# A change to a kernel

A Trainium2 kernel in Tile. Each change is traced through the code before it is run; then its result is given, and at the end why.

## The kernel

This version passes the check below. Parts that the changes do not touch are left out, as marked.

~~~python
import heapq
import math
from contextlib import ExitStack
import numpy as np
import concourse.bass as bass
import concourse.tile as tile
from concourse import mybir
from concourse._compat import with_exitstack
from concourse.masks import make_identity
F32 = mybir.dt.float32
I32 = mybir.dt.int32
I16 = mybir.dt.int16
AF = mybir.ActivationFunctionType
ALU = mybir.AluOpType
AX = mybir.AxisListType
PSUM = bass.MemoryType.PSUM
DRAM = bass.MemoryType.DRAM
P = 128
HOP = 512
H, DH = 8, 64
NF = 256
LUT = 4096
NC4 = HOP // P
EPS = 1e-5
SHARE = dict(rows=5.0, copy=2.5, norm=11.0, turn=0.7, rotary=4.2, scores=6.4, exps=1.5, head=3.5,
             pair=0.8, gate=3.5, silu=0.8, group=7.0, affine=5.0)
TIMES = dict(rows=3, copy=5, norm=2, turn=4, rotary=4, scores=4, exps=1, head=8, pair=4, gate=1,
             silu=1, group=1, affine=1)
WHOLE = sum(SHARE[k] * TIMES[k] for k in SHARE)
RING = 8
UNITS = 32
SLOT = 24
HALF = SLOT // 2
STARTS = (0, 2, 4, *range(6, 35))
AFF = -985.0
SLACK, PATIENT, QUICK = 800.0, 18000, (2, 32)
FROM, TO, LEAD, NARROW = -900.0, -899.0, 8.0, 2
NT = 3
TWO_PI32 = float(np.float32(2.0 * np.pi))
ANG = TWO_PI32 / LUT
PI32 = TWO_PI32 / 2.0
TO_IDX = float(np.float32(LUT / (2.0 * np.pi)))
RSQRT_SEED = 0x5F3759DF
DMA_NS = 500.0
class Plan:
    WAIT = 300.0
    LAND = 2500.0
    OWN = 0.8
    def __init__(self):
        self.ops = []
        self.other = {}
        self.wait = []
        self.slack = self.WAIT
    def add(self, key, eng, dur, fn, r=(), w=(), other=None):
        if other:
            self.other[len(self.ops)] = other
        self.wait.append(self.slack)
        self.ops.append((key, eng, dur, fn, tuple(r), tuple(w)))
    def named(self, name):
        return {x for o in self.ops for x in (*o[4], *o[5]) if x[0] == name}
# ... lines 61 to 77 left out
    def emit(self):
        ops = self.ops
        after = [[] for _ in ops]
# ... lines 81 to 110 left out
        while left:
# ... lines 112 to 137 left out
            for j in after[i]:
                same = ops[j][1] == e and e != "SP"
                at[j] = max(at[j], end + (0.0 if same else self.wait[i]))
                count[j] -= 1
                if count[j] == 0:
# ... lines 143 to 145 left out
def tile_audio_tower(ctx: ExitStack, tc: tile.TileContext, t: dict, out: bass.AP):
    nc = tc.nc
    n_seq, S = t["frames"].shape[0], t["frames"].shape[3]
    STEP = (S - 1) // NT
    N = S - STEP * (NT - 1)
    assert STEP + 1 == N <= P
    ROW0 = [i * STEP for i in range(NT)]
    N_X, N_IX, N_TRIG, N_HOT, N_PA = 2, 5, 5, 4, 4
    const = ctx.enter_context(tc.tile_pool(name="const", bufs=1))
    psum = ctx.enter_context(tc.tile_pool(name="psum", bufs=1, space=PSUM))
    dram = ctx.enter_context(tc.tile_pool(name="dram", bufs=1, space=DRAM))
    ident = const.tile([P, P], F32, name="ident")
    make_identity(nc, ident)
    xT_d = dram.tile([P, NC4, n_seq * S], F32, name="xT_d")
    sums_d = dram.tile([NF // UNITS, 2, n_seq, UNITS, S], F32, name="sums_d")
    f_d = dram.tile([NF // UNITS, P, 2, NC4, UNITS], F32, name="f_d")
    wv_d = dram.tile([NC4, P, HOP], F32, name="wv_d")
    h_d = dram.tile([n_seq, S, HOP], F32, name="h_d")
    class Buffers:
        def __init__(self, name, pool, psum, n_rows=2):
# ... lines 166 to 170 left out
            def sb(key, *shape):
                return pool.tile([P, *shape], F32, name=f"{name}_{key}")
# ... lines 173 to 182 left out
            self.xnT = sb("xnT", NC4, S)
# ... lines 184 to 201 left out
            self.st = sb("st", NT, nc.vector.BN_STATS_DIM)
# ... lines 203 to 207 left out
        def k(self, key, *i):
            return (self.name, key, *i)
        def banks(self, *i):
            return [self.k("W", x) for x in i]
        def every(self, key, n):
            return [self.k(key, x) for x in range(n)]
        def load(self, plan, key, src, r=()):
            i = self.n_ring % self.n_rows
            self.n_ring += 1
            plan.add(key, "SP", DMA_NS, lambda: nc.sync.dma_start(self.ring[i], src), r,
                     (self.k("ring", i),))
            return i
    def copy(plan, key, eng, n, dst, src, r, w):
        if eng == "ACT":
            plan.add(key, eng, 220 + 0.833 * n, lambda: nc.scalar.copy(dst, src), r, w)
        else:
            plan.add(key, eng, 160 + 1.042 * n, lambda: nc.vector.tensor_copy(dst, src), r, w,
                     (220 + 0.833 * n, lambda: nc.scalar.copy(dst, src)))
    def rsqrt(plan, key, val, r, u, kv, kr, ku, early):
        def seed():
            nc.vector.tensor_scalar(
                u.bitcast(I32), val.bitcast(I32), 1, None, ALU.logical_shift_right
            )
            nc.vector.tensor_scalar(
                r.bitcast(I32), u.bitcast(I32), -1.0, float(RSQRT_SEED), ALU.mult, ALU.add
            )
        def newton():
            for _ in range(3):
                nc.vector.scalar_tensor_tensor(u, r, -0.5, r, ALU.mult, ALU.mult)
                nc.vector.tensor_tensor(u, u, val, ALU.mult)
                nc.vector.scalar_tensor_tensor(r, u, 1.5, r, ALU.add, ALU.mult)
        def patient():
            for _ in range(3):
                nc.gpsimd.tensor_tensor(u, r, r, ALU.mult)
                nc.gpsimd.tensor_tensor(u, u, val, ALU.mult)
                nc.gpsimd.tensor_scalar(u, u, -0.5, 1.5, ALU.mult, ALU.add)
                nc.gpsimd.tensor_tensor(r, r, u, ALU.mult)
# ... lines 245 to 251 left out
            def stats(i=i):
                nc.vector.bn_stats(x.st[:N, i, :], x.h[:N, i, :])
                nc.vector.bn_aggr(x.mv[:N, i, :], x.st[:N, i, :])
# ... lines 255 to 271 left out
    def transposed(plan, key, x):
        for c in range(NC4):
            def go(c=c):
                for i in range(NT):
                    nc.tensor.transpose(
                        x.W[:, c, ROW0[i] : ROW0[i] + N], x.h[:N, i, c * P : (c + 1) * P],
                        ident[:N, :N],
                    )
            plan.add(key, "PE", 400, go, x.rows_of, x.banks(c))
    def rows(plan, key, x, lhsT, src, r, order=range(NT), src_r=(), banks=(0, 1, 2)):
        for c in range(NC4):
            k = x.load(plan, key, src[c], src_r)
            for to, i in zip(banks, order):
                plan.add(
                    key, "PE", 970,
                    lambda c=c, i=i, k=k, to=to: nc.tensor.matmul(
                        x.W[:N, to, :], lhsT[:, c, ROW0[i] : ROW0[i] + N], x.ring[k],
                        start=(c == 0), stop=(c == NC4 - 1)
                    ),
                    (*r, x.k("ring", k)), x.banks(to),
                )
    def columns(plan, key, x, bank, src, y=None):
        y = y or x
        k = x.load(plan, key, src)
        w = x.ring[k].rearrange("p (c n) -> p c n", n=P)
        for c in range(NC4):
            plan.add(
                key, "PE", 600,
                lambda c=c: nc.tensor.matmul(y.W[:, bank, :S], w[:, c, :], x.xnT[:, c, :],
                                             start=(c == 0), stop=(c == NC4 - 1)),
                (x.k("xnT"), x.k("ring", k)), y.banks(bank),
            )
    def attention(plan, keys, sq, x, eng, swap_m=None, early=False, quick=False):
        done = [0.0]
        plan.slack = plan.WAIT if early else SLACK
        def step(stage=None):
            if stage:
                done[0] += SHARE[stage]
            return keys(done[0] / WHOLE)
        def residual(key, load):
            for i in range(NT):
                f0 = 1 if i and not load else 0
                d, s = h_d[sq, ROW0[i] + f0 : ROW0[i] + N, :], x.h[f0:N, i, :]
                if load:
                    plan.add(key, "SP", DMA_NS, lambda d=d, s=s: nc.sync.dma_start(s, d),
                             (("h_d", sq),), x.rows_of)
                else:
                    plan.add(key, "SP", DMA_NS, lambda d=d, s=s: nc.sync.dma_start(d, s),
                             x.rows_of, (("h_d", sq),))
        hs, probs, room, us = x.rows_of, x.probs, x.room, x.every("u", 2)
# ... lines 322 to 366 left out
                def go(i=i, b=b, y=y):
                    for a in range(2):
                        nc.tensor.matmul(
                            y.W[:N, b + a, :S], qk[a * DH : a * DH + DH, 0, ROW0[i] : ROW0[i] + N],
                            qk[a * DH : a * DH + DH, 1, :], start=True, stop=True)
# ... lines 372 to 386 left out
        key = step("exps")
        for a0 in (0, H // 2):
            def exps(a0=a0):
                if eng == "DVE":
                    nc.scalar.activation(x.prob[:N, a0 : a0 + H // 2], x.prob[:N, a0 : a0 + H // 2],
                                         AF.Exp)
                for a in range(a0, a0 + H // 2):
                    for i in range(NT if eng == "ACT" else 0):
                        nc.scalar.activation(x.prob[:N, a, i, :], x.prob[:N, a, i, :], AF.Exp,
                                             accum_out=x.sm[:N, i, a : a + 1])
                if a0:
                    nc.scalar.activation(x.lu[:1, 0:1], x.lu[:1, 0:1], AF.Silu)
# ... lines 399 to 408 left out
        for hd in range(H):
            key = step("head")
            a, d = hd, hd % 2
            y, y3 = x.sets[-1 - hd % len(x.sets)], x.sets[hd // 2 % len(x.sets)]
            plan.add(key, "SP", DMA_NS,
                     lambda hd=hd, d=d: nc.sync.dma_start(x.dec[d], t["decay"][hd]),
                     (), (us[d],))
            for jj in range(NT):
                j = NT - 1 - jj
                def go(a=a, jj=jj, j=j, y=y):
                    for i in range(NT):
                        nc.tensor.transpose(
                            y.W[:N, jj, ROW0[i] : ROW0[i] + N],
                            x.prob[:N, a, i, ROW0[j] : ROW0[j] + N], ident[:N, :N],
                        )
                plan.add(key, "PE", 400, go, (probs[a],), y.banks(jj))
            def decayed(a=a, d=d, y=y):
                window = x.dec[d][:N].rearrange("p (a s) -> p a s", a=1)
                w3 = bass.AP(
                    tensor=window.tensor, offset=window.offset,
                    ap=[list(window.ap[0]), [STEP, NT], [1, S]],
                )
                nc.vector.tensor_tensor(x.prob[:N, a], y.W[:N, :NT, :S], w3, ALU.mult)
            plan.add(key, "DVE", 1150, decayed, (us[d], *y.banks(0, 1, 2)),
                     (probs[a],))
            if hd % 2 == 0:
                continue
            for jj in range(NT):
                def go(g=hd // 2, jj=jj, y3=y3):
                    for b in range(2):
                        nc.tensor.matmul(
                            y3.W[b * DH : (b + 1) * DH, 3, :S],
                            x.v[:N, jj, g, b * DH : (b + 1) * DH],
                            x.prob[:N, 2 * g + b, jj, :], start=(jj == 0), stop=(jj == NT - 1))
                plan.add(key, "PE", 650, go, (*probs[hd - 1 : hd + 1], hs[hd // 2]), y3.banks(3))
            plan.add(step("pair"), "DVE", 550,
                     lambda g=hd // 2, y3=y3: nc.vector.tensor_copy(x.yT[:, g, :], y3.W[:, 3, :S]),
                     y3.banks(3), (hs[hd // 2],),
                     (450, lambda g=hd // 2, y3=y3: nc.scalar.copy(x.yT[:, g, :], y3.W[:, 3, :S])))
        key = step("gate")
# ... lines 449 to 451 left out
        plan.add(step("silu"), "ACT", 1270,
                 lambda y=y: nc.scalar.activation(x.u, y.W[:, :, :S], AF.Silu),
                 y.banks(0, 1, 2, 3), us)
        key = step("group")
        def tables():
            nc.sync.dma_start(x.of_head, t["of_head"])
            nc.sync.dma_start(x.head_w, t["head_w"])
        plan.add(key, "SP", 2 * DMA_NS, tables, (), (room[2],))
        if eng == "ACT":
            plan.add(key, "ACT", 1300,
                     lambda: nc.scalar.activation(x.sqT, x.yT, AF.Square), hs, room[:2])
        else:
            plan.add(key, "DVE", 1460,
                     lambda: nc.vector.tensor_tensor(x.sqT, x.yT, x.yT, ALU.mult), hs, room[:2],
                     (1240, lambda: nc.scalar.activation(x.sqT, x.yT, AF.Square)))
        for i in range(NT):
            def sums(i=i):
                for c in range(NC4):
                    nc.tensor.matmul(x.W[:N, 0, i * H : (i + 1) * H],
                                     x.sqT[:, c, ROW0[i] : ROW0[i] + N], x.of_head[:, c, :],
                                     start=(c == 0), stop=(c == NC4 - 1))
            plan.add(key, "PE", 820, sums, room, x.banks(0))
        def variance():
            f = lambda tl: tl[:N].rearrange("p i h -> p (i h)")
            nc.vector.scalar_tensor_tensor(f(x.gv), f(x.sm), EPS, f(x.sm), ALU.mult, ALU.mult)
            nc.vector.scalar_tensor_tensor(
                f(x.gv), x.W[:N, 0, : NT * H], 1.0 / DH, f(x.gv), ALU.mult, ALU.add)
# ... lines 479 to 481 left out
        def factors():
            for i in range(NT):
                nc.tensor.transpose(x.W[:H, 1, ROW0[i] : ROW0[i] + N], x.gr[:N, i, :], ident[:N, :N])
        plan.add(step("turn"), "PE", 400, factors, (x.k("gr"),), x.banks(1))
        plan.add(step(), "DVE", 500,
                 lambda: nc.vector.tensor_copy(x.rT, x.W[:H, 1, :S]), x.banks(1), (room[1],))
        key = step("turn")
        for c in range(NC4):
            plan.add(key, "PE", 610,
                     lambda c=c: nc.tensor.matmul(x.W[:, c, :S], x.head_w[:, c, :], x.rT,
                                                  start=True, stop=True),
                     room[1:], x.banks(c))
        key = step("affine")
        plan.add(key, "DVE", 1460,
                 lambda: nc.vector.tensor_tensor(x.sqT, x.yT, x.W[:, :, :S], ALU.mult),
                 (*hs, *x.banks(0, 1, 2, 3)), room[:2])
        residual(step(), True)
        for c in range(NC4):
            plan.add(key, "DVE", 530,
                     lambda c=c: nc.vector.scalar_tensor_tensor(
                         x.u[:, c, :], x.sqT[:, c, :], gnb[:, c : c + 1], x.u[:, c, :],
                         ALU.add, ALU.mult),
                     room[:2], us)
        rows(plan, step("rows"), x, x.u, t["wo"], us)
        plan.add(step("copy"), "DVE", 1760,
                 lambda: nc.vector.tensor_tensor(x.h[:N], x.h[:N], W3, ALU.add),
                 x.banks(0, 1, 2), hs)
        residual(step(), False)
        layernorm(plan, step("norm"), x, early or quick)
        transposed(plan, step("turn"), x)
        key = step("copy")
        copy(plan, key, eng, NC4 * S, x.u, x.W[:, :, :S], x.banks(0, 1, 2, 3), us)
        plan.add(key, "SP", DMA_NS,
                 lambda: nc.sync.dma_start(xT_d[:, :, sq * S : (sq + 1) * S], x.u),
                 us, (("xT_d", sq),))
    def output(plan, key, sq, x, second=False):
        plan.slack = SLACK
        room, hs, sums, us = x.room, x.rows_of, x.u, x.every("u", 2)
        hres, h, order = x.hres, x.h, (0, 1, 2)
        if second:
            wide = x.wide[:, 3 * NT * S : 3 * NT * S + 2 * NT * HOP]
            hres, h = (wide[:, i * NT * HOP : (i + 1) * NT * HOP].rearrange("p (i d) -> p i d", d=HOP)
                       for i in range(2))
            sums, us, room, hs, order = x.xnT, [x.k("xnT")], x.probs[3:5], x.probs[4:7], (3, 0, 1)
        plan.add(key, "SP", 1, lambda: None, (), us)
        for b in range(NF // UNITS):
            m, r0 = b * UNITS // P, b * UNITS % P
            plan.add(key, "SP", DMA_NS,
                     lambda m=m, r0=r0, b=b: nc.sync.dma_start(
                         sums[r0 : r0 + UNITS, 2 * m : 2 * m + 2, :],
                         sums_d[b, :, sq].rearrange("k n s -> n k s")),
                     (("sums_d", sq, b), *us), (x.k("sums", sq, b),))
        for i in range(NT):
            plan.add(
                key, "SP", DMA_NS,
                lambda i=i: nc.sync.dma_start(
                    hres[:N, i, :], h_d[sq, ROW0[i] : ROW0[i] + N, :]),
                (("h_d", sq),), room,
            )
        rows(plan, key, x, sums, t["proj"],
             (*us, *(x.k("sums", sq, b) for b in range(NF // UNITS))), banks=order)
        for j, n in ((0, 3),) if not second else ((0, 1), (1, 2)):
            plan.add(key, "ACT", 220 + 427 * n,
                     lambda j=j, n=n: nc.scalar.activation(
                         h[:N, j : j + n], x.W[:N, order[j] : order[j] + n, :], AF.Silu),
                     x.banks(*order[j : j + n]), hs)
        plan.add(key, "DVE", 1760,
                 lambda: nc.vector.tensor_tensor(h[:N], h[:N], hres[:N], ALU.add),
                 room, hs)
        for i in range(NT):
            f0 = 1 if i else 0
            plan.add(
                key, "SP", DMA_NS,
                lambda i=i, f0=f0: nc.sync.dma_start(
                    out[sq, ROW0[i] + f0 : ROW0[i] + N, :], h[f0:N, i, :]),
                hs, (("out", sq, i),),
            )
    pools = {}
    now = {}
    used = {}
    def new(name, i, shape, dt=F32, bufs=1, pool="work"):
        now[name, i] = pools[pool].tile(shape, dt, tag=name, name=name, bufs=bufs)
        return now[name, i]
    def place(name, bufs):
        used[name] = used.get(name, -1) + 1
        return used[name] % bufs
    def every(i):
        return [("ix", i, z) for z in range(SLOT)]
    def ffn_round(plan, k0, blk, ring):
        plan.slack = plan.WAIT
        r, sq0 = len(ring), ring[0]
        n_banks = -(-r // 4)
        inside = [min(4, r - 4 * bk) for bk in range(n_banks)]
        spread = {1: 4, 2: 2, 3: 1, 4: 1}
        full = SLOT if r > 1 else 4 * N_HOT
        sizes = [full, 8, 4, 4] if not k0 else [full]
        slots, room = [[]], sizes[-1]
        for c in range(NC4):
            for n in range(UNITS):
                b0 = 0
                while b0 < r:
                    if not room:
                        slots.append([])
                        sizes = sizes[: max(1, len(sizes) - 1)]
                        room = sizes[-1]
                    nb = min(room, r - b0)
                    slots[-1].append((n, c, b0, nb, sizes[-1] - room))
                    b0 += nb
                    room -= nb
        banks, hot, xs, fs = {}, {}, {}, {}
        key = k0
        for parts in slots:
            first, last = parts is slots[0], parts is slots[-1]
            L = sum(o[3] for o in parts)
            E = L * S
            for c in dict.fromkeys(o[1] for o in parts):
                if c not in xs:
                    y, fz = xs[c], fs[c] = place("xT", N_X), place("f", N_X)
                    plan.add(key - 10, "SP", DMA_NS,
                             lambda c=c, fz=fz: nc.sync.dma_start(
                                 new("f", fz, [P, 2, UNITS], bufs=N_X), f_d[blk, :, :, c, :]),
                             ("f_d",), (("f", fz),))
                    if k0 or c > 1:
                        plan.add(key - 10, "SP", DMA_NS,
                                 lambda c=c, y=y: nc.sync.dma_start(
                                     xT[:, y, : r * S], xT_d[:, c, sq0 * S : (sq0 + r) * S]),
                                 [("xT_d", sq) for sq in ring], (("xT", y),))
            for n, c in dict.fromkeys((o[0] // 4 * 4, o[1]) for o in parts):
                if (n, c) not in hot:
                    z = hot[n, c] = place("hot", N_HOT)
                    plan.add(key - 4, "SP", DMA_NS,
                             lambda n=n, c=c, z=z: nc.sync.dma_start(
                                 new("hot", z, [P, 4, 2, 32], bufs=N_HOT),
                                 t["hot"][:, c, blk * UNITS + n : blk * UNITS + n + 4]),
                             (), (("hot", z),))
            x = [place("ix", N_IX) for _ in range(2)]
            for n, c, b0, nb, at in parts:
                def index(x=x, n=n, b0=b0, nb=nb, at=at, y=xs[c], fz=fs[c]):
                    f = now["f", fz]
                    nc.vector.tensor_scalar(
                        ix[:, x[0], at * S : (at + nb) * S],
                        xT[:, y, b0 * S : (b0 + nb) * S],
                        f[:, 0, n : n + 1], f[:, 1, n : n + 1], ALU.mult, ALU.add)
                def index_act(x=x, n=n, b0=b0, nb=nb, at=at, y=xs[c], fz=fs[c]):
                    f = now["f", fz]
                    nc.scalar.activation(
                        ix[:, x[0], at * S : (at + nb) * S],
                        xT[:, y, b0 * S : (b0 + nb) * S], AF.Identity,
                        bias=f[:, 1, n : n + 1], scale=f[:, 0, n : n + 1])
# ... lines 631 to 633 left out
            def quarter(x=x, E=E):
                nc.vector.tensor_scalar(
                    ix[:, x[1], :E], ix[:, x[0], :E], float(LUT // 4), None, ALU.add)
            plan.add(key, "DVE", 170 + 0.26 * E, quarter, every(x[0]), every(x[1]))
            def mask(x=x, E=E):
                for i in ([slice(x[0], x[1] + 1)] if x[0] < x[1] else [slice(i, i + 1) for i in x]):
                    nc.vector.tensor_scalar(ix[:, i, :E], ix[:, i, :E], LUT - 1, LUT // 2,
                                            ALU.bitwise_and, ALU.bitwise_xor)
            plan.add(key, "DVE", 170 + 0.26 * 2 * E, mask, (), [*every(x[0]), *every(x[1])])
            for k in (1, 0):
                w = sorted(place("trig", N_TRIG) for _ in range(2))
                run = L // len(w)
                assert run * len(w) == L
                def sines(k=k, x=x, w=w, run=run, L=L):
                    if len(w) > 1:
                        o = trig[:, w[0] : w[1] + 1 : w[1] - w[0], : run * S]
                        i = ix[:, x[1 - k], : L * S].rearrange("p (h e) -> p h e", h=2)
                    else:
                        o, i = trig[:, w[0], : L * S], ix[:, x[1 - k], : L * S]
                    nc.scalar.activation(o, i, AF.Sin, bias=-PI32, scale=ANG)
                plan.add(key, "ACT", 115 + 0.8333 * E, sines, every(x[1 - k]),
                         [("trig", h) for h in w])
                if first:
                    banks[k] = [place("pa", N_PA) for _ in range(n_banks)]
                for h, z in enumerate(w):
                    mine = [(n, c, b, at + b - b0 - h * run) for n, c, b0, nb, at in parts
                            for b in range(b0, b0 + nb) if 0 <= at + b - b0 - h * run < run]
                    def go(k=k, z=z, mine=mine, first=first and h == 0):
                        step = 4 if 1 in inside else 2
                        for some in dict.fromkeys((n // step, c) for n, c, *_ in mine):
                            for bk, p in enumerate(banks[k]):
                                q = inside[bk]
                                wide = spread[q]
                                for n, c, b, at in mine:
                                    if (n // step, c) != some or b // 4 != bk:
                                        continue
                                    g = b - 4 * bk + q * (n % wide)
                                    nc.tensor.matmul(
                                        sums_W[:, p, :][g * 32 : g * 32 + 32, :S],
                                        now["hot", hot[n // 4 * 4, c]][:, n % 4, k, :],
                                        trig[:, z, at * S : (at + 1) * S],
                                        start=(n < wide and c == 0),
                                        stop=(n >= UNITS - wide and c == NC4 - 1),
                                    )
                    plan.add(key - 1, "PE", 156 * run, go,
                             (("trig", z), *(("hot", hot[o[0] // 4 * 4, o[1]]) for o in mine)),
                             [("pa", p) for p in banks[k]])
                key += L / SLOT
                if not last:
                    continue
                for bk, p in enumerate(banks[k]):
                    q, sq = inside[bk], sq0 + 4 * bk
                    plan.add(key, "DVE", 490,
                             lambda p=p, rows=32 * q * spread[q]: nc.vector.tensor_copy(
                                 new("part", 0, [P, S])[:rows], sums_W[:rows, p, :S]),
                             (("pa", p),), ("part",),
                             (450, lambda p=p, rows=32 * q * spread[q]: nc.scalar.copy(
                                 new("part", 0, [P, S])[:rows], sums_W[:rows, p, :S])))
                    def store(k=k, q=q, sq=sq):
                        part, wide = now["part", 0], spread[q]
                        if wide == 1:
                            nc.sync.dma_start(
                                sums_d[blk, k, sq : sq + q].rearrange("q n s -> (q n) s"),
                                part[: q * 32])
                            return
                        for g in range(4):
                            b, u = g % q, g // q
                            nc.sync.dma_start(sums_d[blk, k, sq + b, u::wide],
                                              part[g * 32 + u : g * 32 + 32 : wide, :])
                    plan.add(key, "SP", DMA_NS * (4 if spread[q] > 1 else 1), store, ("part",),
                             [("sums_d", sq + b, blk) for b in range(q)])
    def load(key, *shape):
        tl = const.tile([P, *shape], F32, name=key)
        nc.sync.dma_start(tl, t[key])
        return tl
    gnb = load("gnb", NC4)
    def affine(plan, key, x):
        both = x.wide[:, : 2 * NC4 * NF]
        whole = x.wide[:, 2 * NC4 * NF : 3 * NC4 * NF].bitcast(I32)
        fs, fb = both[:, : NC4 * NF], both[:, NC4 * NF :]
        wf = x.xnT.rearrange("p c s -> p (c s)")[:, : NC4 * NF]
        probs = x.probs[:4]
        def fetch():
            for tl, key in ((fs, "fw"), (fb, "fb")):
                nc.sync.dma_start(tl.rearrange("p (c n) -> p c n", n=NF), t[key])
        plan.add(key, "SP", 2 * DMA_NS, fetch, (), probs)
        plan.add(key, "ACT", 1100, lambda: nc.scalar.activation(fs, fs, AF.Abs), (), probs)
        for z in range(NC4):
            cols = slice(z * NF, (z + 1) * NF)
            b, i, w = fb[:, cols], whole[:, cols], wf[:, cols]
            k = x.k("fb", z)
            for dur, go in (
                    (230, lambda b=b: nc.vector.tensor_scalar(b, b, TO_IDX, None, ALU.mult)),
                    (230, lambda b=b, i=i: nc.vector.tensor_copy(i, b)),
                    (230, lambda i=i, w=w: nc.vector.tensor_copy(w, i)),
                    (370, lambda b=b, w=w: nc.vector.tensor_tensor(b, b, w, ALU.subtract)),
                    (230, lambda i=i: nc.vector.tensor_scalar(i, i, LUT - 1, None, ALU.bitwise_and)),
                    (230, lambda i=i, w=w: nc.vector.tensor_copy(w, i)),
                    (370, lambda b=b, w=w: nc.vector.tensor_tensor(b, b, w, ALU.add))):
                plan.add(key, "DVE", dur, go, probs, (k,))
        for z in range(2 * NC4):
            a, k = fs[:, z * P : (z + 1) * P], x.k("fs", z)
            for dur, go in (
                    (170, lambda a=a: nc.vector.tensor_scalar(a, a, 1.0, None, ALU.add)),
                    (900, lambda a=a: nc.vector.reciprocal(a, a)),
                    (170, lambda a=a: nc.vector.tensor_scalar(a, a, TO_IDX, None, ALU.mult))):
                plan.add(key, "DVE", dur, go, probs, (k,))
        def store():
            b4 = both.rearrange("p (k c n) -> p k c n", k=2, n=NF)
            for blk in range(NF // UNITS):
                nc.sync.dma_start(f_d[blk], b4[:, :, :, blk * UNITS : (blk + 1) * UNITS])
        plan.add(key, "SP", NF // UNITS * DMA_NS, store,
                 [*(x.k("fb", z) for z in range(NC4)), *(x.k("fs", z) for z in range(2 * NC4))],
                 ("f_d", x.k("xnT"), *probs))
    plan = Plan()
    PS = psum.tile([P, 8, 512], F32, name="PS")
    A, sums_W = Buffers("a", const, PS[:, :4]), PS[:, 4:]
    pools["work"] = ctx.enter_context(tc.tile_pool(name="work", bufs=1))
    ix = pools["work"].tile([P, N_IX, SLOT * S], I16, name="ix")
    trig = pools["work"].tile([P, N_TRIG, HALF * S], F32, name="trig")
    xT = pools["work"].tile([P, N_X, RING * S], F32, name="xT")
    def opening(plan):
# ... lines 756 to 761 left out
        def key(*name):
            dead.append(("o", *name))
            return dead[-1]
        def room(n):
            for z in spaces:
                if z[2] - z[1] >= n:
                    z[1] += n
                    return z[0][:, z[1] - n : z[1]]
            assert False, n
        def sb(*shape):
            tl = room(int(np.prod(shape)))
            if len(shape) == 1:
                return tl
            names = "abc"[: len(shape)]
            return tl.rearrange(f"p ({' '.join(names)}) -> p {' '.join(names)}",
                                **dict(zip(names, shape)))
        prio = [0.0]
        def at(k):
            prio[0] = -1000.0 + k
        def op(eng, dur, fn, r=(), w=()):
            plan.add(prio[0], eng, dur, fn, r, w)
        def fetch(dst, src, w):
            op("SP", DMA_NS, lambda: nc.sync.dma_start(dst, src), (), w)
        kw = [*(A.k("W", z) for z in range(4)), *(key("W", z) for z in range(4))]
        first = room(NC4 * S + NC4 * HOP)
        frames = first[:, : NC4 * S].rearrange("p (c s) -> p c s", s=S)
        dct = first[:, NC4 * S :].rearrange("p (c d) -> p c d", d=HOP)
# ... lines 789 to 793 left out
        h, hn, v = sb(NT, HOP), sb(NT, HOP), sb(NT, HOP)
        xnT, table, turn = sb(NC4, S), sb(4, S), sb(4, S)
        raw = [sb(S) for _ in range(2)]
        qk = [sb(2, S) for _ in range(NC4)]
# ... lines 798 to 805 left out
        gv, gr, gu = ([sb(NT, H // 2) for _ in range(2)] for _ in range(3))
        st, mv = sb(NT, nc.vector.BN_STATS_DIM), sb(NT, 2)
        lv, lr, lu = sb(NT), sb(NT), sb(NT)
        spare = trig[:, 4, : NC4 * S].rearrange("p (c s) -> p c s", s=S)
# ... lines 810 to 826 left out
        def root(val, r, u, k_val, k_r, k_u):
            rsqrt(plan, prio[0], val, r, u, k_val, k_r, k_u, True)
        at(0)
        for c in range(NC4):
            fetch(frames[:, c], t["frames"][0][:, c], (kf[c],))
            fetch(dct[:, c], t["dct"][c], (kd[c],))
        def swaps():
            for i in range(2):
                nc.vector.tensor_copy(swap_m[:, i::2], ident[:, 1 - i :: 2])
# ... lines 836 to 839 left out
                op("PE", 1050, lambda c=c, i=i: nc.tensor.matmul(
                    PS[:N, 4 + i, :], frames[:, c, ROW0[i] : ROW0[i] + N], dct[:, c],
                    start=(c == 0), stop=(c == NC4 - 1)), (kf[c], kd[c]), (kw[4 + i],))
        def norm(src, k_src):
            root_in = [k_mv[i] for i in range(NT)]
            op("DVE", 200, lambda: nc.vector.tensor_scalar(
                lv[:N], mv[:N, :, 1], 1.0, EPS, ALU.mult, ALU.add), root_in, (k_lv,))
            root(lv[:N], lr[:N], lu[:N], k_lv, k_lr, k_lu)
            for i in range(NT):
                op("DVE", 550, lambda i=i: nc.vector.tensor_scalar(
                    hn[:N, i, :], src(i), mv[:N, i, 0:1], lr[:N, i : i + 1],
                    ALU.subtract, ALU.mult), (k_mv[i], k_lr, k_src[i]), (khn[i],))
        def stats(i, src, k):
            def go():
                nc.vector.bn_stats(st[:N, i, :], src)
                nc.vector.bn_aggr(mv[:N, i, :], st[:N, i, :])
            op("DVE", 850, go, (k,), (k_mv[i],))
# ... lines 857 to 860 left out
        def turned(W, kW):
            for i in range(NT):
                for c in range(NC4):
                    op("PE", 135, lambda i=i, c=c: nc.tensor.transpose(
                        W[:, c, ROW0[i] : ROW0[i] + N], hn[:N, i, c * P : (c + 1) * P],
                        ident[:N, :N]), (khn[i],), (kW[c],))
# ... lines 867 to 869 left out
                op("DVE", 480, lambda c=c: nc.vector.tensor_copy(xnT[:, c], PS[:, c, :S]),
                   (kw[c],), (kx[c],))
# ... lines 872 to 895 left out
        op("DVE", 2300, lambda: nc.vector.tensor_reduce(means, w3, AX.X, ALU.add), wvs, (key("means"),))
        op("DVE", 180, lambda: nc.vector.tensor_scalar(means, means, 1.0 / DH, None, ALU.mult),
           (), (("o", "means"),))
        op("DVE", 2300, lambda: nc.vector.tensor_tensor(
            w3, w3, means.unsqueeze(2).to_broadcast((P, NC4 * H, DH)), ALU.subtract),
           (("o", "means"),), wvs)
# ... lines 902 to 907 left out
                op("PE", 930, lambda c=c, i=i, jj=jj: nc.tensor.matmul(
                    PS[:N, 4 + jj, :], xnT[:, c, ROW0[i] : ROW0[i] + N], wv[:, c],
                    start=(c == 0), stop=(c == NC4 - 1)), (kx[c], *wvs), (kw[4 + jj],))
# ... lines 911 to 913 left out
        for g in range(NC4):
            at(10 + g)
            for b, w, k_w in ((0, wq[g], kwq[g]), (1, wk[g], kwk[g])):
                w, z = w.rearrange("p (c n) -> p c n", n=P), 2 * b
                for c in range(NC4):
                    op("PE", 450, lambda w=w, c=c, z=z: nc.tensor.matmul(
                        PS[:, z, :S], w[:, c, :], xnT[:, c], start=(c == 0), stop=(c == NC4 - 1)),
                       (kx[c], k_w), (kw[z],))
                rw, k_rw = raw[b], k_raw[b]
                op("ACT", 430, lambda rw=rw, z=z: nc.scalar.copy(rw, PS[:, z, :S]), (kw[z],), (k_rw,))
                op("PE", 600, lambda rw=rw, z=z: nc.tensor.matmul(
                    PS[:, z + 1, :S], swap_m, rw, start=True, stop=True), (k_rw, k_swap), (kw[z + 1],))
                tn = turn[:, 2 * b : 2 * b + 2]
                op("DVE", 830, lambda b=b, tn=tn, z=z: nc.vector.tensor_tensor(
                    tn, PS[:, z : z + 2, :S], table[:, b::2], ALU.mult),
                   (k_table, *kw[z : z + 2]), (k_turn[b],))
                op("DVE", 480, lambda g=g, b=b, tn=tn: nc.vector.tensor_tensor(
                    qk[g][:, b], tn[:, 0], tn[:, 1], ALU.add), (k_turn[b],), (kqk[g][b],))
            for i in range(NT):
                z = 4 + (g * NT + i) % 2 * 2
                m, km = mx[(g * NT + i) % 4], k_mx[(g * NT + i) % 4]
                def score(g=g, i=i, z=z):
                    for a in range(2):
                        nc.tensor.matmul(
                            PS[:N, z + a, :S], qk[g][a * DH : a * DH + DH, 0, ROW0[i] : ROW0[i] + N],
                            qk[g][a * DH : a * DH + DH, 1, :], start=True, stop=True)
                op("PE", 690, score, kqk[g], kw[z : z + 2])
                op("DVE", 830, lambda m=m, z=z: nc.vector.tensor_reduce(
                    m[:N], PS[:N, z : z + 2, :S], AX.X, ALU.max, negate=True), kw[z : z + 2], (km,))
                def exps(g=g, i=i, z=z, m=m):
                    for a in range(2):
                        nc.scalar.activation(prob[:N, 2 * g + a, i, :], PS[:N, z + a, :S], AF.Exp,
                                             bias=m[:N, a : a + 1], scale=1.0,
                                             accum_out=sm[:N, i, 2 * g + a : 2 * g + a + 1])
# ... lines 948 to 950 left out
        for c in range(NC4):
            fetch(wo[c], t["wo"][c], (kwo[c],))
        for g in range(NC4):
            at(14 + g / 8)
            w = wg[g].rearrange("p (c n) -> p c n", n=P)
            for c in range(NC4):
                op("PE", 450, lambda g=g, w=w, c=c: nc.tensor.matmul(
                    PS[:, 3, :S], w[:, c, :], xnT[:, c], start=(c == 0), stop=(c == NC4 - 1)),
                   (kx[c], kwg[g]), (kw[3],))
            op("ACT", 430, lambda g=g: nc.scalar.copy(gate[:, g], PS[:, 3, :S]), (kw[3],), (kg[g],))
        at(15)
        op("ACT", 2650, lambda: nc.scalar.activation(gate, gate, AF.Silu),
           [("o", "sm", NC4 - 1, i) for i in range(NT)], kg)
        for g in range(NC4):
            at(20 + g)
            for hd in (2 * g, 2 * g + 1):
                for jj in range(NT):
                    z = (4, 5, 7)[jj]
                    def pieces(hd=hd, jj=jj, z=z):
                        for i in range(NT):
                            nc.tensor.transpose(
                                PS[:N, z, ROW0[i] : ROW0[i] + N],
                                prob[:N, hd, i, ROW0[NT - 1 - jj] : ROW0[NT - 1 - jj] + N], ident[:N, :N])
                    op("PE", 320, pieces, [("o", "e", hd, i) for i in range(NT)], (kw[z],))
                    op("DVE", 480, lambda hd=hd, jj=jj, z=z: nc.vector.tensor_tensor(
                        pd[hd % 4][:N, jj], PS[:N, z, :S], dec[hd][:N, jj * STEP : jj * STEP + S], ALU.mult),
                       (k_dec[hd], kw[z]), (k_pd[hd % 4][jj],))
            def product(g=g):
                for jj in range(NT):
                    for b in range(2):
                        nc.tensor.matmul(
                            PS[b * DH : (b + 1) * DH, 6, :S],
                            v[:N, jj, g * P + b * DH : g * P + (b + 1) * DH],
                            pd[(2 * g + b) % 4][:N, jj, :], start=(jj == 0), stop=(jj == NT - 1))
            op("PE", 1800, product, (*k_pd[2 * g % 4], *k_pd[2 * g % 4 + 1], *kv), kw[6:7])
            op("ACT", 430, lambda g=g: nc.scalar.activation(sqT[:, g], PS[:, 6, :S], AF.Square),
               kw[6:7], (ks[g], k_table))
            op("DVE", 480, lambda g=g: nc.vector.tensor_copy(yT[:, g], PS[:, 6, :S]), kw[6:7], (ky[g], *k_turn))
            if g % 2 == 0:
                continue
            half, hd = g // 2, slice(g // 2 * H // 2, (g // 2 + 1) * H // 2)
            z = 3 if g == 1 else 7
            at(22.7 if g == 1 else 23.5)
            for i in range(NT):
                for c in (g - 1, g):
                    op("PE", 110, lambda c=c, i=i, g=g, hd=hd, z=z: nc.tensor.matmul(
                        PS[:N, z, i * H // 2 : (i + 1) * H // 2], sqT[:, c, ROW0[i] : ROW0[i] + N],
                        of_head[:, c, hd], start=(c == g - 1), stop=(c == g)), (ks[c], k_oh), (kw[z],))
            s3, u, r, w = sm[:N, :, hd], gv[half][:N], gr[half][:N], gu[half][:N]
            k_u, k_r, k_w = k_gv[half], k_gr[half], k_gu[half]
            op("DVE", 180, lambda u=u, s3=s3: nc.vector.scalar_tensor_tensor(
                u, s3, EPS, s3, ALU.mult, ALU.mult),
               [("o", "sm", c, i) for c in (g - 1, g) for i in range(NT)], (k_u,))
            op("DVE", 200, lambda u=u, z=z: nc.vector.scalar_tensor_tensor(
                u, PS[:N, z, : NT * H // 2].rearrange("p (i h) -> p i h", i=NT), 1.0 / DH, u,
                ALU.mult, ALU.add), (kw[z],), (k_u,))
            root(u, r, w, k_u, k_r, k_w)
            for i in range(NT):
                op("PE", 140, lambda i=i, r=r, z=z: nc.tensor.transpose(
                    PS[: H // 2, z, ROW0[i] : ROW0[i] + N], r[:, i, :], ident[:N, :N]), (k_r,), (kw[z],))
            op("DVE", 480, lambda half=half, z=z: nc.vector.tensor_copy(
                rT[half][: H // 2], PS[: H // 2, z, :S]), (kw[z],), (k_rT[half],))
            for c in (g - 1, g):
                op("PE", 600, lambda c=c, z=z, half=half: nc.tensor.matmul(
                    PS[:, z, :S], head_w[half][: H // 2, c, :], rT[half][: H // 2], start=True, stop=True),
                   (k_rT[half], k_hw), (kw[z],))
                op("DVE", 480, lambda c=c, z=z: nc.vector.tensor_tensor(
                    sqT[:, c], yT[:, c], PS[:, z, :S], ALU.mult), (kw[z], ky[c]), (ks[c],))
                op("DVE", 530, lambda c=c: nc.vector.scalar_tensor_tensor(
                    gate[:, c], sqT[:, c], gnb[:, c : c + 1], gate[:, c], ALU.add, ALU.mult),
                   (ks[c],), (kg[c],))
        at(23.8)
        for c in range(NC4):
            for i in range(NT):
                op("PE", 930, lambda c=c, i=i: nc.tensor.matmul(
                    PS[:N, 4 + i, :], gate[:, c, ROW0[i] : ROW0[i] + N], wo[c],
                    start=(c == 0), stop=(c == NC4 - 1)), (kg[c], kwo[c]), (kw[4 + i],))
        at(24)
        for i in range(NT):
            op("DVE", 650, lambda i=i: nc.vector.tensor_tensor(
                h[:N, i], h[:N, i], PS[:N, 4 + i, :], ALU.add), (kw[4 + i],), (kh[i],))
            stats(i, h[:N, i], kh[i])
        norm(lambda i: h[:N, i], kh)
        turned(sums_W, kw[4:])
        for c in range(NC4):
            op("ACT" if c % 2 == 0 else "DVE", 430 if c % 2 == 0 else 480,
               lambda c=c: (nc.vector.tensor_copy if c % 2 else nc.scalar.copy)(xts[c], PS[:, 4 + c, :S]),
               (kw[4 + c],), (k_xts[c], ("o", "xts", c)))
        for c in range(NC4):
            op("SP", DMA_NS, lambda c=c: nc.sync.dma_start(xT_d[:, c, :S], xts[c]),
               (k_xts[c], ("o", "xts", c)), (("xT_d", 0),) if not c else (("xT_d", 0, c),))
        for i in range(NT):
            f0 = 1 if i else 0
            op("SP", DMA_NS, lambda i=i, f0=f0: nc.sync.dma_start(
                h_d[0, ROW0[i] + f0 : ROW0[i] + N, :], h[f0:N, i]), (kh[i],), (("h_d", 0),))
        stands = [*(("pa", z) for z in range(N_PA)), *(("trig", z) for z in range(N_TRIG) if z != 4),
                  *(z for i in range(N_IX) for z in every(i))]
        plan.add(-999.0, "POOL", 1, lambda: None, (), [*dead, *stands])
    affine(plan, AFF, A)
    opening(plan)
    attention(plan, lambda x: FROM + (TO - FROM) * x, 1, A, "ACT", None, True)
    life = NF // UNITS
    n_rounds = STARTS[-1] + life
    rings, key_of = [], [0.0]
    for rd in range(n_rounds):
        rings.append([q for q, st in enumerate(STARTS) if st <= rd < st + life])
        key_of.append(key_of[-1] + 2.0 * UNITS * NC4 * len(rings[-1]) / SLOT)
    times, p, k = [], 2, max(TO, 0.0)
    while p < n_seq:
        due = [(key_of[STARTS[q]] - LEAD - k) / (q - p + 1) for q in range(p, n_seq)]
        for _ in range(int(np.argmin(due)) + 1):
            times.append(k)
            k += min(due)
            p += 1
    times.append(k)
    events = []
    for rd in range(n_rounds):
        events.append((key_of[rd], 3, lambda rd=rd: ffn_round(plan, key_of[rd], rd % life, rings[rd])))
    shift = [0.0] * len(times)
    for q, st in enumerate(STARTS):
        b = int(q > 0 and STARTS[q - 1] == st)
        k = key_of[st + life] + 3 + b
        after = [i for i, y in enumerate(times[:-1]) if y >= k]
        if after:
            k = times[after[0]] + shift[after[0]]
            shift[after[0]] += 7.5
        events.append((k, 0, lambda k=k, q=q, second=b == 1 and not after: output(
            plan, k, q, A, second)))
    for i in range(len(times) - 1):
        k, e = times[i] + shift[i], times[i + 1]
        narrow = len(rings[int(np.searchsorted(key_of, k, "right")) - 1]) <= NARROW
        events.append((k, 1, lambda k=k, e=e, i=i, narrow=narrow: attention(
            plan, lambda x: k + (e - k) * x, 2 + i, A, "ACT" if narrow else "DVE",
            quick=QUICK[0] <= i + 2 < QUICK[1])))
    for _, _, go in sorted(events, key=lambda y: y[:2]):
        go()
    with tc.manual_schedule():
        plan.emit()
def _constants(S):
    f = np.float32
    k = np.arange(HOP)[:, None].astype(np.float64)
    tt = np.arange(HOP)[None, :].astype(np.float64)
    d = np.cos(np.pi * (2.0 * tt + 1.0) * k / (2.0 * HOP))
    scale = np.full((HOP, 1), np.sqrt(2.0 / HOP))
    scale[0, 0] = np.sqrt(1.0 / HOP)
    dct = (scale * d).astype(f)
    c = {"dct": _rows(dct.T)}
    half = DH // 2
    sv = ((np.arange(0, DH, 2, dtype=f) + f(0.4 * DH)) / f(1.4 * DH)).astype(f)
    power = (np.arange(S, dtype=f) / f(512)).astype(f)
    zeta = np.power(sv[None, :].astype(np.float64), power[:, None]).astype(f)
    freq = (np.arange(half, dtype=f) / f(half)).astype(np.float64)
    inv_freq = (f(1.0) / np.power(10000.0, freq).astype(f)).astype(f)
    ang = (np.arange(S, dtype=f)[:, None] * inv_freq[None, :]).astype(np.float64)
    sin, cos = np.sin(ang).astype(f), np.cos(ang).astype(f)
    both = []
    for val in (cos, sin):
        for z in (zeta, (f(1.0) / zeta).astype(f)):
            both.append(np.tile(np.repeat(val * z, 2, axis=-1).T, (2, 1)))
    for b in both[2:]:
        b[0::2] *= f(-1.0)
    c["turn_qk"] = np.ascontiguousarray(np.stack(both, 1))
    lo, hi = f(math.log(1.0 / 32)), f(math.log(1.0 / 512))
    step = np.arange(H, dtype=f) / f(H - 1)
    lin = (lo * (f(1.0) - step) + hi * step).astype(f)
    lin[-1] = hi
    gam = (f(1.0) - np.exp(lin.astype(np.float64)).astype(f)).astype(f)
    off = (S - 1) // NT * (NT - 1)
    dist = np.abs(np.arange(P)[:, None] + off - np.arange(off + S)[None, :])
    dec = np.power(gam.astype(np.float64)[:, None, None], dist[None].astype(np.float64))
    c["decay"] = dec.astype(f)
    d = np.arange(HOP)
# ... lines 1123 to 1125 left out
def _features(w):
    return np.ascontiguousarray(w.reshape(-1, P, w.shape[-1]).transpose(1, 0, 2))
def _rows(w):
    return np.ascontiguousarray(w.reshape(-1, P, w.shape[-1]))
def _columns(w):
    return np.ascontiguousarray(
        w.reshape(NC4, P, NC4, P).transpose(2, 1, 0, 3)
    ).reshape(NC4, P, HOP)
def _layout(x, W_Q, W_K, W_V, W_G, W_O, gn_weight, gn_bias, W, B_param, attn_cos, attn_sin, pc, psn):
    nb, length = x.shape
    pad = HOP - length % HOP
    S = (length + pad) // HOP
    fr = np.pad(x, ((0, 0), (0, pad))).reshape(nb, S, NC4, P)
    a = {"frames": np.ascontiguousarray(fr.transpose(0, 3, 2, 1))}
    def heads(w):
        return w.transpose(1, 0, 2).reshape(HOP, H * DH)
# ... lines 1142 to 1149 left out
    a["fw"], a["fb"] = _features(W.T), _features(B_param.T)
    n = np.arange(NF)
    att = np.stack([_features(attn_cos.T), _features(attn_sin.T)], 2)
    hot = np.zeros((P, NC4, NF, 2, 32), np.float32)
    hot[:, :, n, :, n % 32] = att.transpose(3, 0, 1, 2)
    a["hot"] = hot
    pr = np.stack([pc.T.reshape(-1, P, HOP), psn.T.reshape(-1, P, HOP)], 1)
    a["proj"] = np.ascontiguousarray(pr.reshape(-1, P, HOP))
    a.update(_constants(S))
    return a, S
_ARGS = [
# ... lines 1161 to 1164 left out
def kernel(**inputs):
    import concourse.bacc as bacc
    from concourse.bass_utils import run_bass_kernel_spmd
    arrays, S = _layout(*(np.asarray(inputs[k]) for k in _ARGS))
    nb = np.asarray(inputs["x"]).shape[0]
    nc = bacc.Bacc("TRN2", target_bir_lowering=False, num_devices=1,
                   dynamic_dma_scratch_size=1024)
    aps = {
        k: nc.dram_tensor(f"in_{k}", a.shape, mybir.dt.from_np(a.dtype), kind="ExternalInput").ap()
        for k, a in arrays.items()
    }
    out = nc.dram_tensor("out", (nb, S, HOP), F32, kind="ExternalOutput").ap()
# ... lines 1177 to 1181 left out
~~~

## The check

Each version is built for the chip and then run in the instruction-level simulator with its race detector on. The run must end, and the outputs must be finite and agree with the reference within bounds. A version can fail by a data race, a semaphore race, a deadlock, NaN or inf, wrong values, a read of memory that it has not written, or a refusal by the build. The simulator fills memory that was never written with NaN and refuses most reads of bytes that still belong to an earlier tile. Tile gives a tile its slot at its first write; tiles of one tag take their slots in the order in which the code first writes them, while other ready work may be reordered; a deadlock over slots is found when the kernel is built.

## Change 1, to the kernel above

~~~diff
--- before.py
+++ after.py
@@ -556,6 +556,68 @@
                     out[sq, ROW0[i] + f0 : ROW0[i] + N, :], h[f0:N, i, :]),
                 hs, (("out", sq, i),),
             )
+    def closing(plan, key, sq, x):
+        plan.slack = SLACK
+        us, last = x.every("u", 2), (n_rounds - 1) % life
+        whose, r1 = last * UNITS // P, last * UNITS % P
+        wide = x.wide[:, 3 * NT * S : 3 * NT * S + (2 * NT + 2) * HOP].rearrange("p (i d) -> p i d", d=HOP)
+        hres, h, ends = wide[:, :NT], wide[:, NT : 2 * NT], wide[:, 2 * NT :]
+        def fetch():
+            for g in range(P // UNITS):
+                for k in range(2):
+                    nc.sync.dma_start(ends[g * UNITS : (g + 1) * UNITS, k, :],
+                                      t["proj"][2 * whose + k][r1 : r1 + UNITS])
+        ours = x.k("closing")
+        plan.add(key, "SP", 1, lambda: None, (), (*us, *x.probs[3:], ours))
+        plan.add(key, "POOL", 2000, lambda: nc.gpsimd.memset(
+            x.u[r1 : r1 + UNITS, 2 * whose : 2 * whose + 2, :], 0.0), (ours,), (x.k("sums", sq, last),))
+        plan.add(key, "SP", 2 * P // UNITS * DMA_NS, fetch, (ours,), (x.k("ends"),))
+        for b in range(NF // UNITS):
+            if b == last:
+                continue
+            m, r0 = b * UNITS // P, b * UNITS % P
+            plan.add(key, "SP", DMA_NS,
+                     lambda m=m, r0=r0, b=b: nc.sync.dma_start(
+                         x.u[r0 : r0 + UNITS, 2 * m : 2 * m + 2, :],
+                         sums_d[b, :, sq].rearrange("k n s -> n k s")),
+                     (("sums_d", sq, b), ours), (x.k("sums", sq, b),))
+        for i in range(NT):
+            plan.add(
+                key, "SP", DMA_NS,
+                lambda i=i: nc.sync.dma_start(
+                    hres[:N, i, :], h_d[sq, ROW0[i] : ROW0[i] + N, :]),
+                (("h_d", sq), ours), (x.k("res", i),))
+        for c in range(NC4):
+            j = x.load(plan, key, t["proj"][c])
+            some = range(c // 2 * 4, c // 2 * 4 + 4)
+            for i in range(NT):
+                plan.add(
+                    key, "PE", 1050,
+                    lambda c=c, i=i, j=j: nc.tensor.matmul(
+                        x.W[:N, i, :], x.u[:, c, ROW0[i] : ROW0[i] + N], x.ring[j],
+                        start=(c == 0), stop=False),
+                    (ours, *(x.k("sums", sq, b) for b in some), x.k("ring", j)), x.banks(i))
+        for k in (1, 0):
+            for i in range(NT):
+                plan.add(
+                    key, "PE", 1050,
+                    lambda k=k, i=i: nc.tensor.matmul(
+                        x.W[:N, i, :], x.xnT[:, k, ROW0[i] : ROW0[i] + N], ends[:, k, :],
+                        start=False, stop=(k == 0)),
+                    (x.k("ends"), ("last", k)), x.banks(i))
+        for i in range(NT):
+            f0 = 1 if i else 0
+            plan.add(key, "ACT", 650,
+                     lambda i=i: nc.scalar.activation(h[:N, i], x.W[:N, i, :], AF.Silu),
+                     (ours, *x.banks(i)), (x.k("end", i),))
+            plan.add(key, "DVE", 650,
+                     lambda i=i: nc.vector.tensor_tensor(
+                         h[:N, i], h[:N, i], hres[:N, i], ALU.add),
+                     (x.k("res", i),), (x.k("end", i),))
+            plan.add(key, "SP", DMA_NS,
+                     lambda i=i, f0=f0: nc.sync.dma_start(
+                         out[sq, ROW0[i] + f0 : ROW0[i] + N, :], h[f0:N, i, :]),
+                     (x.k("end", i),), (("out", sq, i),))
     pools = {}
     now = {}
     used = {}
@@ -567,14 +629,14 @@
         return used[name] % bufs
     def every(i):
         return [("ix", i, z) for z in range(SLOT)]
-    def ffn_round(plan, k0, blk, ring):
+    def ffn_round(plan, k0, blk, ring, final):
         plan.slack = plan.WAIT
         r, sq0 = len(ring), ring[0]
         n_banks = -(-r // 4)
         inside = [min(4, r - 4 * bk) for bk in range(n_banks)]
         spread = {1: 4, 2: 2, 3: 1, 4: 1}
         full = SLOT if r > 1 else 4 * N_HOT
-        sizes = [full, 8, 4, 4] if not k0 else [full]
+        sizes = [full, 8, 4, 4] if not k0 else [4, 4, 8, *[full] * 7] if final else [full]
         slots, room = [[]], sizes[-1]
         for c in range(NC4):
             for n in range(UNITS):
@@ -683,6 +745,12 @@
                     continue
                 for bk, p in enumerate(banks[k]):
                     q, sq = inside[bk], sq0 + 4 * bk
+                    if final:
+                        plan.add(key, "DVE", 490,
+                                 lambda k=k, p=p: nc.vector.tensor_copy(A.xnT[:, k, :], sums_W[:, p, :S]),
+                                 (("pa", p), *(() if k else (A.k("xnT"),))),
+                                 (("last", k), *((A.k("xnT"),) if k else ())))
+                        continue
                     plan.add(key, "DVE", 490,
                              lambda p=p, rows=32 * q * spread[q]: nc.vector.tensor_copy(
                                  new("part", 0, [P, S])[:rows], sums_W[:rows, p, :S]),
@@ -1065,9 +1133,15 @@
     times.append(k)
     events = []
     for rd in range(n_rounds):
-        events.append((key_of[rd], 3, lambda rd=rd: ffn_round(plan, key_of[rd], rd % life, rings[rd])))
+        events.append((key_of[rd], 3, lambda rd=rd: ffn_round(
+        plan, key_of[rd], rd % life, rings[rd], rd == n_rounds - 1)))
     shift = [0.0] * len(times)
+    assert len(rings[-1]) == 1
     for q, st in enumerate(STARTS):
+        if q == n_seq - 1:
+            events.append((key_of[st + life - 1] + 4, 0, lambda k=key_of[st + life - 1] + 4: closing(
+                plan, k, n_seq - 1, A)))
+            continue
         b = int(q > 0 and STARTS[q - 1] == st)
         k = key_of[st + life] + 3 + b
         after = [i for i, y in enumerate(times[:-1]) if y >= k]
~~~

### Trace

1. The diff, hunk by hunk:
   - New `closing`: uses `x.u`, a slice of `x.wide`, `x.ring`, `x.W` banks 0-2, `x.xnT`, and keys "closing", "ends", "res", "end", "sums".
   - `ffn_round` gains `final` and, for it, a slot list `[4, 4, 8, *[full] * 7]`.
   - With `final`, the two sums banks are copied into `A.xnT[:, k, :]` under `("last", k)`; "part" and the `sums_d` store are skipped.
   - The event loop passes `rd == n_rounds - 1`, asserts a single sequence in the last ring, and replaces the last `output` with `closing`.

2. Numbers. `STARTS` has 32 entries and ends at 34, so `life` = 8 and `n_rounds` = 42. The last round is 41, with `blk` = 1 and ring [31]; sequence 30 ended with round 40. The assert holds. `last` = 41 % 8 = 1, so `whose` = 0 and `r1` = 32. S is not printed. The Silu cost of 1270 over 4·S elements suggests about 313, giving STEP 104 and N 105, which satisfies `STEP + 1 == N`.

3. Do the final slots cover all work exactly? For r = 1, `full = 4 * N_HOT` = 16, not 24. The total is 4·32 = 128 pieces. `room = sizes[-1]` starts at 16, and each new slot drops the last entry: seven slots of 16 make 112, then 8, 4, 4 reach 128. No slot is left empty. `at = sizes[-1] - room` starts at 0 in each slot.

4. Trig halves. Slots have L = 16, 8, 4, 4, so `run` = 8, 4, 2, 2 and the assert on divisibility holds. The last slot has n = 28..31 with c = 3: half 0 takes 28, 29 and half 1 takes 30, 31. Hot tiles come in fours; the last slots need 4, 2, 1, 1 of them, at most `N_HOT` = 4, and every boundary is a multiple of 4. The `("hot", z)` keys guard reuse. Round 0 already has a single sequence with slots of 4 and 8, so these shapes are not new.

5. Accumulation in the sums banks. `spread[1]` = 4, so g = n % 4. `start=(n < 4 and c == 0)` fires once for each 32-partition quadrant, in the first slot. The Trainium skill (PSUM page) states that `first_mm` clears bank × written quadrants, so four groups in different quadrants are independent. All 128 rows and columns :S are written before the copy.

6. Is the folding over four groups right? Group g has nonzero rows only for its n; the `hot` columns put zeros in the others. Earlier `store` took `part[g * 32 + u : ... : wide]` for u = g // q = 0, b = g % q = 0 when q is 1. That gives one pause: for q = 1, g % 1 = 0 and u = g // 1 = g, so rows n = g, g+4, ... come from group g. This agrees. `ends` repeats `proj[k][32:64]` in all four 32-partition blocks, so a matmul over 128 partitions sums each n once. The zero rows add 0. `proj` is stacked as 2m + cos/sin, and `ends[:, k]` takes `2 * whose + k`, matching `xnT[:, k]`.

7. Does the main part count block 1 twice or read stale data? `memset` writes `u[32:64, 0:2, :]` to 0.0 and is keyed `("sums", 31, 1)`. Matmuls for c = 0, 1 read sums keys b = 0..3, so they follow it; c = 2, 3 read 4..7. Other blocks of sequence 31 are stored in rounds 34..40 as blk 2..7, 0. GpSimd writes SBUF at partition 32, not PSUM. All rows of `u` are thus defined.

8. Who held `u` before? Event order is ffn 41 at (key_of[41], 3), output 30 at key_of[41]+3, closing at +4. Output 30 is not `second`, since STARTS[29] = 32 ≠ 33. Its loads and matmuls read `us`. Closing's first op writes `us`, `probs[3:]` and `ours`, so it follows them; memset, loads, residual loads and `fetch` all read `ours`.

9. The `wide` slice. It starts at 3·3·313 = 2817 and takes 8·512 = 4096 elements, ending at 6913. Eight heads take 8·939 = 7512. `probs[3:]` covers heads 3..7, elements 2817 to 7512, provided `prob` lies in `wide` as the `second` branch implies; the allocation is left out. Output 30's `hres` goes under `room`; `second` likewise starts at head 3 to stay away from it. The parts: `hres` 0..2, `h` 3..5, `ends` 6..7, with no overlap.

10. `xnT`. The k = 1 copy writes `A.k("xnT")`, after every earlier reader in `columns`. The k = 0 copy reads that key, so it follows k = 1. Could a later user overwrite it? Output 30 keeps `sums` in `x.u`, and attention 31 is added well before. Closing reads `("last", k)`, each written in ffn 41, which is added earlier. The copy is [128, S] fp32 PSUM to SBUF on DVE, legal.

11. Output accumulation. Bank i gets c = 0 with start, c = 1..3, then k = 1, k = 0 with stop. Every one writes `x.banks(i)`, so the write order on that key keeps the sequence. Banks 0-2 are apart from `sums_W` at banks 4-7. Output 30's Silu reads banks 0-2 before closing's first write. Shapes are [128,105] by [128,512], one bank.

12. Tail. Silu writes `("end", i)`, the DVE add writes it again and reads `("res", i)`, then the DMA reads it. Rows `f0` onward match `output`. Ring loads use `("ring", i)` for reuse. Lambda defaults bind c, i, j, k. `n_rounds` and `life` are assigned before the events run.

13. A stuck wait? No key is read before a producer in add order: `ours`, ends, res, sums and last all have writers. The final round does not depend on closing, so no cycle appears. `emit` and the `Buffers` allocation are partly left out and are not guessed at.

14. Forecast. No certain fault was found. The riskiest access is the matmul on `x.xnT[:, k]` with `ends`; it closes by `("last", k)`, the `A.k("xnT")` write on k = 1, and the noop that writes `x.probs[3:]`. The version should pass.

Verdict before the run: it passes the check (chance of passing: 87 in 100).

### Result

The version passed the check.

## Why change 1 passed

A near version produced NaN or inf:

~~~text
NonfiniteError: sums_d_69 has 20032 nan elements, 100%
~~~

From that version to this one (the hunks that bear on the fault; one other is left out):

~~~diff
--- before.py
+++ after.py
@@ -559,16 +559,21 @@
     def closing(plan, key, sq, x):
         plan.slack = SLACK
-        us, last = x.every("u", 2), NF // UNITS - 1
-        rows_of = [P, P, P - UNITS, P - UNITS]
-        ends = x.wide[:, NT * HOP : (NT + 2) * HOP].rearrange("p (k d) -> p k d", d=HOP)
+        us, last = x.every("u", 2), (n_rounds - 1) % life
+        whose, r1 = last * UNITS // P, last * UNITS % P
+        wide = x.wide[:, 3 * NT * S : 3 * NT * S + (2 * NT + 2) * HOP].rearrange("p (i d) -> p i d", d=HOP)
+        hres, h, ends = wide[:, :NT], wide[:, NT : 2 * NT], wide[:, 2 * NT :]
         def fetch():
             for g in range(P // UNITS):
                 for k in range(2):
                     nc.sync.dma_start(ends[g * UNITS : (g + 1) * UNITS, k, :],
-                                      t["proj"][2 + k][P - UNITS :])
+                                      t["proj"][2 * whose + k][r1 : r1 + UNITS])
         ours = x.k("closing")
-        plan.add(key, "SP", 1, lambda: None, (), (*us, *x.room, *x.rows_of, ours))
+        plan.add(key, "SP", 1, lambda: None, (), (*us, *x.probs[3:], ours))
+        plan.add(key, "POOL", 2000, lambda: nc.gpsimd.memset(
+            x.u[r1 : r1 + UNITS, 2 * whose : 2 * whose + 2, :], 0.0), (ours,), (x.k("sums", sq, last),))
         plan.add(key, "SP", 2 * P // UNITS * DMA_NS, fetch, (ours,), (x.k("ends"),))
-        for b in range(last):
+        for b in range(NF // UNITS):
+            if b == last:
+                continue
             m, r0 = b * UNITS // P, b * UNITS % P
             plan.add(key, "SP", DMA_NS,
@@ -581,15 +586,15 @@
                 key, "SP", DMA_NS,
                 lambda i=i: nc.sync.dma_start(
-                    x.hres[:N, i, :], h_d[sq, ROW0[i] : ROW0[i] + N, :]),
+                    hres[:N, i, :], h_d[sq, ROW0[i] : ROW0[i] + N, :]),
                 (("h_d", sq), ours), (x.k("res", i),))
         for c in range(NC4):
             j = x.load(plan, key, t["proj"][c])
-            some = range(4) if c < 2 else range(4, last)
+            some = range(c // 2 * 4, c // 2 * 4 + 4)
             for i in range(NT):
                 plan.add(
                     key, "PE", 1050,
                     lambda c=c, i=i, j=j: nc.tensor.matmul(
-                        x.W[:N, i, :], x.u[: rows_of[c], c, ROW0[i] : ROW0[i] + N],
-                        x.ring[j][: rows_of[c]], start=(c == 0), stop=False),
+                        x.W[:N, i, :], x.u[:, c, ROW0[i] : ROW0[i] + N], x.ring[j],
+                        start=(c == 0), stop=False),
                     (ours, *(x.k("sums", sq, b) for b in some), x.k("ring", j)), x.banks(i))
         for k in (1, 0):
~~~

The easiest place to break is which feature block never reaches `sums_d`. With `final`, `ffn_round` copies both banks to `A.xnT` and hits `continue` before `store`. That round is 41, called with `rd % life` = 41 % 8 = 1, so block 1 of sequence 31 is missing from DRAM. `last = (n_rounds - 1) % life` also gives 1. The load loop skips it by `if b == last`, the memset zeroes `x.u[32:64, 0:2, :]`, and `fetch` takes projection rows 32 to 63 of planes 0 and 1 to match.

The near version had `last = NF // UNITS - 1` = 7 and `for b in range(last)`. It loaded blocks 0 to 6, block 1 included, from a DRAM region no round wrote, and left out block 7, which was stored. One load `sums_d[b, :, sq]` has 2 · 32 · 313 = 20032 elements, exactly the message's count, all NaN. The block is not named there; block 1 follows from the code. It also paired block 1's sums with block 7's projection rows, so initialised DRAM would still have given wrong values (not run).

The deciding rule comes from the code: the skipped block and the deferred block must be one. The check supplies the NaN fill.

The trace in hindsight. The forecast was right. Step 7 decided it, with step 2's `last` = 1: it lists rounds 34..40 as blocks 2..7, 0 and shows block 1 replaced by the memset. Step 6 has false words, "u = g // q = 0": with q = 1, g // q is g, so 0 to 3; its next sentences correct this. Step 2's S was a guess: (1270 − 220) / 0.833 / 4 gives about 315, while 20032 / 64 gives exactly 313, which settles S, STEP 104 and N 105. Step 9 rested on the left-out `prob` allocation and step 13 on the partly left-out `emit`; the clean run settles both for the checker. The other recounted numbers hold.

To carry over. When a last round keeps its result on chip instead of storing it, compute which block that round handles from the rotation (`rd % life`), and check that the skipped load, the zeroed rows and the separately fetched weights all name that block.
